# A change to a kernel

A Trainium2 kernel in raw Bass. Each change is traced through the code before it is run; then its result is given, and at the end why.

## The inputs

From the reference program:

~~~python
kernel_name = 'mk_flamingo_gated_d4_seqx_r8_15da02'
~~~

The reference program's inputs, by name, type and shape:

~~~text
x: float32 [4, 256, 256]
ctx_512: float32 [4, 256, 64]
g_xattn: float32 [4]
g_ffn: float32 [4]
L0_xattn_W_k: float32 [64, 64]
L0_xattn_b_k: float32 [64]
L0_xattn_ln_gamma: float32 [256]
L0_xattn_ln_beta: float32 [256]
L0_ffn_router_w: float32 [256, 64]
L0_ffn_router_bias: float32 [64]
L0_ffn_wg: float32 [64, 256, 64]
L0_ffn_wu: float32 [64, 256, 64]
L0_ffn_wd: float32 [64, 64, 256]
L0_ffn_swg: float32 [2, 256, 256]
L0_ffn_swu: float32 [2, 256, 256]
L0_ffn_swd: float32 [2, 256, 256]
L1_ffn_ln1_w: float32 [256]
L1_ffn_ln2_w: float32 [256]
L1_ffn_Wq: float32 [256, 256]
L1_ffn_Wk: float32 [256, 256]
L1_ffn_Wv: float32 [256, 256]
L1_ffn_Wo: float32 [256, 256]
L1_ffn_A: float32 [256, 16]
L1_ffn_B: float32 [16, 1024]
L1_ffn_W_in_base: float32 [1024, 256]
L1_ffn_W_up_base: float32 [1024, 256]
L1_ffn_W_down: float32 [256, 1024]
L2_xattn_W: float32 [1, 128]
L2_xattn_b: float32 [1]
L2_ffn_w1: float32 [1024, 256]
L2_ffn_b1: float32 [1024]
L2_ffn_ln_g: float32 [1024]
L2_ffn_ln_b: float32 [1024]
L2_ffn_w2: float32 [256, 1024]
L2_ffn_b2: float32 [256]
L3_xattn_Wc: float32 [256, 256]
L3_xattn_bc: float32 [256]
L3_ffn_gamma: float32 [256]
L3_ffn_beta: float32 [256]
L3_ffn_mu: float32 [256, 16, 128]
L3_ffn_scale: float32 [1]
L3_ffn_W1: float32 [16, 256, 64]
L3_ffn_b1: float32 [16, 64]
L3_ffn_W2: float32 [16, 64, 256]
L3_ffn_b2: float32 [16, 256]
~~~

## The kernel

This version passes the check below. Parts that the changes do not touch are left out, as marked.

~~~python
from collections import namedtuple
from contextlib import ExitStack
import numpy as np
import concourse.bass as bass
from concourse import mybir
P = 128
ALU = mybir.AluOpType
ACT = mybir.ActivationFunctionType
F32 = mybir.dt.float32
FR = mybir.dt.float32r
BF16 = mybir.dt.bfloat16
I32 = mybir.dt.int32
AX = mybir.AxisListType.X
B, N, D = 4, 256, 256
# ... lines 15 to 89 left out
def flamingo(nc, I, out):
    with ExitStack() as ctx:
# ... lines 92 to 117 left out
        identb = sb("identb", [P, P], BF16)
        ones = sb("ones", [P, P])
        sel = sb("sel", [96, 16, P], BF16)
        mask_q = sb("mask_q", [P, NT, N], BF16)
        mask_t = sb("mask_t", [P, NT, N], BF16)
# ... lines 123 to 227 left out
        qT = sb("qT", [P, 4, 8, N], BF16)
        kTf = sb("kTf", [99, 4, 8, N], BF16)
# ... lines 230 to 305 left out
        Room = namedtuple("Room", "qT prob otr qst mx mr mst mT rc xn left")
        ROOM = {"A": Room(qT=qT, prob=prob, otr=otr, qst=qst, mx=mx, mr=mr, mst=mstr, mT=mT, rc=rc, xn=xn, left=left),
                "C": Room(qT=qTc, prob=probc, otr=otrc, qst=qstc, mx=mxc, mr=mrc, mst=mstc, mT=mTc, rc=rcc, xn=xnc,
                          left=leftc)}
        def key_operand(L, b, s, h, rows, keys):
# ... lines 311 to 314 left out
            return kTf[rows, s % 4, h % 8, keys]
# ... lines 316 to 356 left out
        def _(sp):
# ... lines 358 to 397 left out
            def stage_load(to, n, cols, sem):
                W(to[:, :].rearrange("p (o i) -> p o i", i=cols),
# ... lines 400 to 424 left out
            def maxima_to_rows(stream, s):
# ... lines 426 to 428 left out
                if L == "l1x":
                    for e in range(2):
                        W(t.qT[64 * e + 48:64 * e + 51, s % 4, 0:4, :], t.mT[12 * e:12 * e + 12, s % 2, :])\
                            .then_inc(S(f"landed{s % 2}"), 16)
                else:
                    W(t.qT[96:99, s % 4, :, :], t.mT[0:24, s % 2, :]).then_inc(S(f"landed{s % 2}"), 16)
# ... lines 435 to 466 left out
        def _(pe):
# ... lines 468 to 472 left out
            def keep_clock(k, n):
                for _ in range(n):
                    mm(bank[k][:, :], identb[:, :], mask_q[:, :, :], start=True, stop=True, skip_group_check=True)
# ... lines 476 to 539 left out
            def down(k, h, u, pair, last_pair=False):
# ... lines 541 to 543 left out
                for m in range(DC):
                    for j, (w, v) in enumerate(((wh, hhi), (wl, hhi), (wh, hlo))):
                        last = mm(bank[2 * m + h][:, :], w[k % 2][:, 2, m * P:(m + 1) * P], v[h][:, :],
                                  start=False, stop=last_pair and j == 2, skip_group_check=True)
# ... lines 548 to 551 left out
            for h in range(HALVES):
                for m in range(DC):
                    mm(bank[2 * m + h][:, :], zero_w[:, :], mask_q[:, :, :], start=True, stop=False,
                       skip_group_check=True)
# ... lines 556 to 581 left out
            for g, (srcs, dst) in enumerate(PREP + PREPB):
# ... lines 583 to 588 left out
                for j, src in enumerate(srcs):
                    if g < len(PREP):
                        last = pe.transpose(bank[g % 4][:, j * P:(j + 1) * P], src, ident[:, :])
                    else:
                        last = pe.transpose(bankb[g % 4][:, j * P:(j + 1) * P], src, identb[:, :])
                last.then_inc(once("prep_made"), 1)
            g = len(PREP + PREPB)
            pe.wait_ge(once("prep_done"), g - 3)
            for m in range(DC):
                for cc in range(DC):
                    last = mm(bank[g % 4][:, m * R:(m + 1) * R], wo[:, cc, m * P:(m + 1) * P], am[:, cc, :],
                              start=cc == 0, stop=cc == DC - 1)
            last.then_inc(once("wa_made"), 1)
            pe.wait_ge(once("prepared"), 1)
            pe.wait_ge(once("prep_done"), len(PREP + PREPB))
            def attention(stream):
                groups, t = GROUPS[stream], ROOM[stream]
                used = [-1]
                def take(key):
                    r, full, half = of_use(stream, key)
                    assert r == used[0] + 1
                    used[0] = r
                    if r >= 2:
                        pe.wait_ge(S(f"left{r % 2}"), r // 2)
                    return full, half
                def has_left(key):
                    r, _, _ = of_use(stream, key)
                    pe.wait_ge(S(f"left{r % 2}"), r // 2 + 1)
                def turn_queries(s, m):
                    L, b, g = groups[s]
                    if m == 0:
                        pe.wait_ge(S("q_parts"), s + 1)
                    _, to = take(("q", s, m))
                    if L == "l1x":
                        src = t.qst[:, s % 2, :].rearrange("p (i h d) -> p i h d", i=NT, d=64)
                        for u in range(4):
                            for i in range(NT):
                                last = pe.transpose(to[:, u * N + i * P:u * N + (i + 1) * P], src[:, i, 2 * u:2 * u + 2, :],
                                                    identb[:, :])
                    else:
                        src = t.qst[:, s % 2, 0:NT * 8 * 48].rearrange("p (i h d) -> p i h d", i=NT, d=48)
                        for j in range(4):
                            for i in range(NT):
                                for strip, c in enumerate((0, 16, 16)):
                                    last = pe.transpose(to[32 * strip:32 * strip + 32, j * N + i * P:j * N + (i + 1) * P],
                                                        src[:, i, 4 * m + j, c:c + 32], identb[:, :])
                    last.then_inc(S("made"), 1)
                def turn_keys(s, m):
                    L, b, g = groups[s]
                    if m == 0:
                        pe.wait_ge(S("kx_parts" if L != "l1f" else "kf_parts"), b + 1 if L != "l1f" else s - FIRST[L, 0] + 1)
                    _, to = take(("k", s, m))
                    for j in range(4):
                        for i in range(NT):
                            dst = slice(j * N + i * P, j * N + (i + 1) * P)
                            if L == "l1x":
                                last = pe.transpose(to[:, dst], kstx[:, i, 4 * m + j, :], identb[:, :])
                            else:
                                src = kstc if L == "l3x" else kstf[:, s % 2, :].rearrange("p (i h d) -> p i h d", i=NT, d=48)
                                for strip, c in enumerate((16, 0, 16)):
                                    last = pe.transpose(to[32 * strip:32 * strip + 32, dst], src[:, i, 4 * m + j, c:c + 32],
                                                        identb[:, :])
                    last.then_inc(S("made"), 1)
                def by_query(s, k):
                    L, b, g = groups[s]
                    n = tiles_before(stream, s) + k
                    to = bank[n % 3]
                    if k == 0:
                        has_left(("q", s, 0))
                        if L == "l1f" or g == 0:
                            has_left(("k", s, 0))
                            if L == "l1x":
                                has_left(("k", s, 1))
                    if L != "l1x" and k == (1 if L == "l1f" else 2):
                        has_left(("q", s, 1))
                        if L == "l1f":
                            has_left(("k", s, 1))
                    if n >= 3:
                        pe.wait_ge(S("maxed"), n - 2)
                    if L == "l1f":
                        i = 0 if k < 2 else 1
                        if i == 0:
                            mm(to[:, :], identb[:, :], mask_q[:, 0:1, 0:P].broadcast_to([P, 4, P]), start=True, stop=False,
                               skip_group_check=True)
                            for j in range(4):
# ... lines 674 to 681 stand in the diff
                                          start=False, stop=True, skip_group_check=True)
                    else:
                        i, j = k // 4, k % 4
                        for f in range(2):
                            if L == "l1x":
                                rows, u = slice(64 * (j % 2), 64 * (j % 2) + 48), 2 * (j // 2) + f
                            else:
                                rows, u = slice(0, 96), 2 * j + f
                            last = mm(to[:, f * N:(f + 1) * N], t.qT[rows, s % 4, u, i * P:(i + 1) * P],
                                      key_operand(L, b, s, 8 * g + 2 * j + f, rows, slice(0, N)), start=True, stop=True,
                                      skip_group_check=True)
                    last.then_inc(S("q_scores"), 1)
                def turn_maxima(s):
                    L, b, g = groups[s]
                    pe.wait_ge(S("max_parts"), s + 1)
                    _, to = take(("m", s))
                    for i in range(NT):
                        last = pe.transpose(to[0:24, i * P:(i + 1) * P], t.mst[:, s % 2, i, :], identb[:, :])
                    last.then_inc(S("made"), 1)
                def by_key(s, k):
                    L, b, g = groups[s]
                    n = tiles_before(stream, s) + k
                    to = bank[3 + n % 2]
                    if k == 0:
                        pe.wait_ge(S(f"landed{s % 2}"), maxima_landed(stream, s))
                        if s == FIRST.get(("l1f", 0)) or L == "l3x" and s == 0:
                            pe.wait_ge(S("key_ones"), 4 if L == "l1f" else 1)
                    if n >= 2:
                        pe.wait_ge(S("probs"), n - 1)
# ... lines 711 to 718 stand in the diff
                        else:
                            mm(to[:, :], identb[:, :], mask_t[:, 1:2, P:N].broadcast_to([P, 4, P]), start=True, stop=False,
                               skip_group_check=True)
                            for j in range(4):
                                h = 4 * (k - 4) + j
                                last = mm(to[:, j * P:(j + 1) * P], kTf[0:99, s % 4, h, P:N], t.qT[0:99, s % 4, h, P:N],
                                          start=False, stop=True, skip_group_check=True)
                    else:
                        ti, j = k // 4, k % 4
                        if L == "l1x":
                            rows, u = slice(64 * (j % 2), 64 * (j % 2) + 51), 2 * (j // 2)
                        else:
                            rows, u = slice(0, 99), 2 * j
                        last = mm(to[:, :], key_operand(L, b, s, 8 * g + 2 * j, rows, slice(ti * P, (ti + 1) * P)),
                                  t.qT[rows, s % 4, u:u + 2, :], start=True, stop=True, skip_group_check=True)
                    last.then_inc(S("scores"), 1)
                def weighted(s, ti):
                    L, b, g = groups[s]
                    half = tiles_of(L) // 2 if L != "l1f" else 4
                    pe.wait_ge(S("probs"), tiles_before(stream, s) + (half if ti == 0 else tiles_of(L)))
                    if ti == 0:
                        if s == FIRST[L, b]:
                            pe.wait_ge(S("vx" if L != "l1f" else "vf"), b + 1)
                        if s > 0:
                            pe.wait_ge(S("oT"), s)
                    to = bank[5]
                    for e in range(2 if L == "l1f" else 1):
                        for j in range(4):
                            strip, h = slice(32 * j, 32 * j + 32), 2 * j + e
                            v = value_operand(L, b, ti, 8 * g + h)
                            if L != "l1f":
                                last = mm(to[strip, :], v, t.prob[4 * ti + j][:, :], start=ti == 0, stop=ti == 1,
                                          skip_group_check=True)
                            elif ti == 0:
                                last = mm(to[strip, e * N:(e + 1) * N], v, t.prob[j][:, e * N:(e + 1) * N], start=e == 0,
                                          stop=False, skip_group_check=True)
                            else:
                                last = mm(to[strip, e * N + P:(e + 1) * N], v, t.prob[4 + h // 4][:, h % 4 * P:(h % 4 + 1) * P],
                                          start=False, stop=True, skip_group_check=True)
                    last.then_inc(S("pv"), 1)
                def rows_again(s):
                    pe.wait_ge(S("oT"), s + 1)
                    to, _ = take(("o", s))
                    for e in range(2):
                        for i in range(NT):
                            last = pe.transpose(to[:, (2 * e + i) * P:(2 * e + i + 1) * P],
                                                t.otr[:, s % 2, e * N + i * P:e * N + (i + 1) * P], ident[:, :])
                    last.then_inc(S("made"), 1)
                def turn_rows(b, which):
                    pe.wait_ge(S("l1f_in"), 2 * b + which + 1)
                    to, _ = take(("t", b, which))
                    four_transposes(pe, to, (tmp, qr)[which], ident[:, :]).then_inc(S("made"), 1)
                def queries_and_keys(b, i, cc):
                    if i == 0 and cc == 0:
                        has_left(("t", b, 0))
                    if cc == 0:
                        take(("qk", b, i))
                    _, to, _ = of_use(stream, ("qk", b, i))
                    last = mm(to[:, :], xT[:, cc, i * P:(i + 1) * P], wqkvT[:, cc, 0:512], start=cc == 0, stop=cc == 1)
                    if cc == 1:
                        last.then_inc(S("made"), 1)
                def values(b, i):
                    if i == 0:
                        take(("v", b))
                    _, to, _ = of_use(stream, ("v", b))
                    for cc in range(DC):
                        last = mm(to[:, i * D:(i + 1) * D], xT[:, cc, i * P:(i + 1) * P], wqkvT[:, cc, 512:768],
                                  start=cc == 0, stop=cc == 1)
                    if i == 1:
                        last.then_inc(S("made"), 1)
                def turn_attended(b):
                    pe.wait_ge(S("at_done"), 2 * b + 2)
                    to, _ = take(("at", b))
                    four_transposes(pe, to, at_c[:, b % 2, :, :], ident[:, :]).then_inc(S("made"), 1)
                def project(b):
                    has_left(("at", b))
                    to, _ = take(("proj", b))
                    for i in range(NT):
                        for cc in range(DC):
                            last = mm(to[:, i * D:(i + 1) * D], atTc[:, cc, i * P:(i + 1) * P], wcT[:, cc, :],
                                      start=cc == 0, stop=cc == 1)
                    last.then_inc(S("made"), 1)
                there = USES[stream]
# ... lines 802 to 896 left out
            def turn_slot_parts():
                pe.wait_ge(S("mu_parts"), 1)
                pe.transpose(bankb[7][0:96, 0:P], mst[:, 0, :, :], identb[:, :]).then_inc(S("mu_partsT_ps"), 1)
# ... lines 900 to 926 left out
            with pe.Fori(0, B // 2) as b:
# ... lines 928 to 936 left out
                for i in range(T0):
                    for cc in range(DC):
                        last = pe.transpose(bankb[0][:, cc * 512 + i * P:cc * 512 + i * P + P], q1[:, i, cc * P:(cc + 1) * P],
                                            identb[:, :])
# ... lines 941 to 952 left out
                for i in range(T0):
                    pe.wait_ge(S("l2f_q2"), i + 1)
                    for f in range(F1 // P):
                        last = pe.transpose(bankb[3 + i][:, f * P:(f + 1) * P], q2[:, i, f * P:(f + 1) * P], identb[:, :])
# ... lines 957 to 968 left out
            with pe.Fori(0, B) as b:
# ... lines 970 to 998 left out
                for i in range(NT):
                    last = pe.transpose(bankb[6][0:96, i * P:(i + 1) * P], mst[:, i, :, :], identb[:, :])
# ... lines 1001 to 1011 left out
                pe.transpose(bankb[2][0:96, 0:P], mst[:, 0, :, :], identb[:, :]).then_inc(S("slot_partsT_ps"), 1)
# ... lines 1013 to 1057 left out
        def _(act):
# ... lines 1059 to 1115 left out
            def attention(stream):
# ... lines 1117 to 1129 left out
                def queries(s, m):
                    if groups[s][0] == "l1x":
                        leaves(("q", s, 0), t.qT[:, s % 4, 0:4, :], lambda full, half: half[:, :])
                    else:
                        leaves(("q", s, m), t.qT[0:96, s % 4, 4 * m:4 * m + 4, :], lambda full, half: half[0:96, :])
# ... lines 1135 to 1277 left out
        def _(dve):
# ... lines 1279 to 1321 left out
            step(V.tensor_copy(sel[:, :, :], heads.unsqueeze(2).broadcast_to([96, 16, P])))
# ... lines 1323 to 1326 left out
            with dve.Fori(0, B // 2) as b:
# ... lines 1328 to 1336 left out
                tt(kv[:, :, :], bank[2][:, 0:T0 * CD].rearrange("p (i d) -> p i d", i=T0),
                   bk_row[:, :].unsqueeze(1).broadcast_to([P, T0, CD]), ALU.add).then_inc(S("kv"), 1)
# ... lines 1339 to 1355 left out
                step(tt(lb0[:, :, 0:E], lg0[:, :, :], rb[:, :].unsqueeze(1).broadcast_to([P, T0, E]), ALU.add),
# ... lines 1357 to 1366 left out
                step(*[tt(ct2[:, :, k, :], ct0[:, :, :], st[:, 4:8].unsqueeze(2).broadcast_to([P, T0, E]), ALU.mult)
# ... lines 1368 to 1418 left out
            step(V.tensor_copy(l2wj[:, 1:P], l2wj[:, 0:1].broadcast_to([CD, P - 1])))
# ... lines 1420 to 1423 left out
            def attention(step, stream):
# ... lines 1425 to 1429 left out
                def operands(s, key):
                    L, b, g = groups[s]
                    m, place = key[2], slice(4 * key[2], 4 * key[2] + 4)
                    if key[0] == "q":
                        out_, rows = t.qT[0:96, s % 4, place, :], slice(0, 96)
# ... lines 1435 to 1441 left out
                    else:
                        out_, rows = kTf[0:96, s % 4, place, :], slice(0, 96)
# ... lines 1444 to 1462 left out
                def results(s):
# ... lines 1464 to 1469 left out
                    if L == "l1x":
                        o = full[:, :].rearrange("p (f i v e d) -> p f i v e d", f=2, i=NT, v=2, e=2)
                        w = t.rc[:, :].rearrange("p (f i v e) -> p f i v e", f=2, i=NT, v=2)
                        step(*[tt(at[:, i, 64 * g:64 * g + 64].rearrange("p (v f e d) -> p f v e d", v=2, f=2, e=2)[:, f],
                                  o[:, f, i, :, :, 0:HD], w[:, f, i, :, :].unsqueeze(3).broadcast_to([P, 2, 2, HD]), ALU.mult)
                               for i in range(NT) for f in range(2)])
                    else:
                        o = full[:, :].rearrange("p (e i j d) -> p e i j d", e=2, i=NT, j=4)
                        w = t.rc[:, :].rearrange("p (e i j) -> p e i j", e=2, i=NT)
                        step(*[tt(at[:, i, 128 * g:128 * g + 128].rearrange("p (j e d) -> p e j d", e=2, d=HD),
                                  o[:, :, i, :, 0:HD], w[:, :, i, :].unsqueeze(3).broadcast_to([P, 2, 4, HD]), ALU.mult)
# ... lines 1481 to 1578 left out
            def scale_slots(ch):
                dve.wait_ge(S("mu_spread"), ch + 1)
                m = mun[:, :, ch * 512:(ch + 1) * 512]
                tt(m, m, bank[6 + ch % 2][:, :].unsqueeze(1).broadcast_to([P, DC, 512]), ALU.mult).then_inc(S("mu_normed"), 1)
# ... lines 1583 to 1675 left out
            with dve.Fori(0, B) as b:
# ... lines 1677 to 1704 left out
                def less_row_max(g):
                    tt(lT[:, 2 * g:2 * g + 2, :], bank[g][:, :].rearrange("p (e t) -> p e t", e=2),
                       rbc[:, :].unsqueeze(1).broadcast_to([P, 2, N]), ALU.add).then_inc(S("lT_less_max"), 1)
# ... lines 1708 to 1721 left out
                for ch in range(4):
                    dve.wait_ge(S("slot_max_all"), ch + 1)
                    lc = lg[:, :, ch * 512:(ch + 1) * 512]
                    tt(lc, lc, bank[4 + ch][:, :].unsqueeze(1).broadcast_to([P, NT, 512]), ALU.add).then_inc(S("logits_less_max"), 1)
                for ch in range(4):
# ... lines 1727 to 1730 left out
                    step(tt(h, up[:, :, 0:SH], cmr[:, es].unsqueeze(2).broadcast_to([P, 4, SH]), ALU.mult))
# ... lines 1732 to 1746 left out
        def _(pool):
# ... lines 1748 to 1754 left out
            step(G.tensor_copy(identb[:, :], ident[:, :]))
# ... lines 1756 to 1758 left out
            step(G.memset(mask_q[:, :, :], 0.0))
            select(mask_q[:, :, :], ALU.is_ge, MASKED, 0, [[P, NT], [-1, N]])
            step(G.memset(mask_t[:, :, :], 0.0))
            select(mask_t[:, :, :], ALU.is_ge, MASKED, 0, [[-P, NT], [1, N]], -1)
# ... lines 1763 to 1818 left out
            def attention(step, stream):
                groups, t = GROUPS[stream], ROOM[stream]
                def six_parts(slots, v, order):
# ... lines 1822 to 1826 left out
                    step(G.tensor_tensor(slots[:, l], rest, slots[:, m], ALU.subtract),
                         *[G.tensor_copy(slots[:, to], slots[:, fro]) for to, fro in copies])
# ... lines 1829 to 1896 left out
                def rows_in(b):
                    pool.wait_ge(S("l1f_xn"), b + 1)
                    for which, (w, dst) in enumerate((("L1_ffn_ln1_w", tmp), ("L1_ffn_ln2_w", qr))):
                        if b > 0:
                            pool.wait_ge(S("made"), of_use(stream, ("t", b - 1, which))[0] + 1)
                        step(G.tensor_tensor(dst[:, :, :], xnf[:, :, :], rowsD[w][:, :].unsqueeze(1).broadcast_to([P, NT, D]),
# ... lines 1903 to 1907 left out
                for sl in range(-4, S_ + 1):
# ... lines 1909 to 1920 left out
                    if stream == "A" and 1 <= sl <= 4:
                        if sl == 1:
                            pool.wait_ge(once("prepared"), 1)
                        step(G.memset(kTf[96:99, sl - 1, :, :], 1.0))
# ... lines 1925 to 1972 left out
~~~

## The check

Each version is built for the chip and then run in the instruction-level simulator with its race detector on. The run must end, and the outputs must be finite and agree with the reference within bounds. A version can fail by a data race, a semaphore race, a deadlock, NaN or inf, wrong values, a read of memory that it has not written, or a refusal by the build. The simulator fills memory that was never written with NaN and refuses most reads of bytes that still belong to an earlier tile.

## Change 1, to the kernel above

~~~diff
--- before.py
+++ after.py
@@ -674,8 +674,8 @@
                                 last = mm(to[:, j * P:(j + 1) * P], t.qT[0:96, s % 4, 4 * k + j, 0:P],
                                           kTf[0:96, s % 4, 4 * k + j, 0:P], start=False, stop=True, skip_group_check=True)
                         else:
-                            mm(to[:, :], identb[:, :], mask_q[:, 1:2, :].broadcast_to([P, 2, N]), start=True, stop=False,
-                               skip_group_check=True)
+                            mm(to[:, :].rearrange("p (f n) -> p f n", f=2)[:, :, P:N], identb[:, :],
+                               mask_q[:, 1:2, P:N].broadcast_to([P, 2, P]), start=True, stop=False, skip_group_check=True)
                             for f in range(2):
                                 h = 2 * (k - 2) + f
                                 last = mm(to[:, f * N:(f + 1) * N], t.qT[0:96, s % 4, h, P:N], kTf[0:96, s % 4, h, :],
@@ -711,8 +711,8 @@
                     if L == "l1f":
                         ti = 0 if k < 4 else 1
                         if ti == 0:
-                            mm(to[:, :], identb[:, :], mask_t[:, 0:1, :].broadcast_to([P, 2, N]), start=True, stop=False,
-                               skip_group_check=True)
+                            mm(to[:, :].rearrange("p (f n) -> p f n", f=2)[:, :, 0:P], identb[:, :],
+                               mask_t[:, 0:1, 0:P].broadcast_to([P, 2, P]), start=True, stop=False, skip_group_check=True)
                             for f in range(2):
                                 last = mm(to[:, f * N:(f + 1) * N], kTf[0:99, s % 4, 2 * k + f, 0:P],
                                           t.qT[0:99, s % 4, 2 * k + f, :], start=False, stop=True, skip_group_check=True)
~~~

### Trace

1. The diff has two hunks, both in the `"l1f"` masked tiles on the PE.
   - Hunk 1, `by_query`, `i == 1` branch (k from 2): the identity matmul that seeds the mask now writes columns P:N of each of two head blocks. Before, it wrote all 512 columns. Touched: `to = bank[n % 3]`, `mask_q[:, 1:2, P:N]`.
   - Hunk 2, `by_key`, `ti == 0` branch (k < 4): the seed now writes columns 0:P of each block. Touched: `to = bank[3 + n % 2]`, `mask_t[:, 0:1, 0:P]`.
   - No semaphore, count or buffer size changes.

2. Shapes, hunk 1. `to[:, :].rearrange("p (f n) -> p f n", f=2)` splits 512 columns into 2 × 256, and `[:, :, P:N]` gives [128, 2, 128]. That covers columns 128..255 and 384..511. The moving operand `mask_q[:, 1:2, P:N]` is [128, 1, 128], broadcast to [128, 2, 128]. Both sides hold 256 elements per partition. In hunk 2 the output is columns 0..127 and 256..383, again 256 against 256. Both stay inside one 2 KiB bank of 512 fp32.

3. Is a strided PSUM output legal for a matmul? The partition dim is still dim 0, and the later dims step 256 and 1 inside the row. The Trainium skill's PSUM page describes a strided output as setting bits only on the columns it addresses, so the form exists on the chip. It warns of slower access for non-contiguous patterns, but the runs here are 128 long. The `mm` helper's body is left out. Printed calls already pair a 2-D output with a 3-D moving operand; the new form has equal rank on both sides.

4. What did the dropped mask columns hold, hunk 1? `select(mask_q[:, :, :], ALU.is_ge, MASKED, 0, [[P, NT], [-1, N]])` runs after a memset to 0.0. The `select` helper is not printed; the call form implies p + 128·i − n ≥ 0 keeps zero. For i = 1 and n = 0: p + 128. For n = 127: p + 1. Both are ≥ 0 for every p, so columns 0:P are all zero. At n = 128 the value is p, kept; at n = 129 and p = 0 it is −1, masked, and this column lies in the part still seeded.

5. Dropped columns, hunk 2: `[[-P, NT], [1, N]], -1` gives −p − 128·ti + n. For ti = 0, n = 128 and p = 127 it is 1; for n = 255 it is larger. Columns P:N are zero. The triangle in 0:P remains seeded.

6. Who initialises the unseeded columns? The score matmuls have `start=False`. Trip k = 2, f = 0: the seed with `start=True` clears the bits of the whole bank on all four quadrants, then sets bits for 128..255 and 384..511. The f = 0 matmul writes `to[:, 0:256]`. Bits at 0..127 are clear, so it overwrites; bits at 128..255 are set, so it adds to the mask. For f = 1, columns 256..383 are overwritten and 384..511 accumulate. Trips k = 3 and k = 5 (heads 2, 3 and 6, 7) repeat this, each with a fresh seed.

7. Same for hunk 2, k = 0: the seed sets 0..127 and 256..383. f = 0 adds at 0..127 and overwrites 128..255; f = 1 adds at 256..383 and overwrites 384..511. At k = 3 heads 6 and 7 do likewise. Could stale data or NaN of a first-used bank survive? A clear bit means overwrite element by element, so neither enters the sum.

8. Could f = 0 disturb f = 1's seed? It has no start and writes disjoint columns. Its `stop=True` has no effect on bits per the Trainium skill's PSUM page. Seed and scores all cover 128 output partitions, so no inactive row of a quadrant arises.

9. Order against readers. The seed follows `pe.wait_ge(S("maxed"), n - 2)` for n ≥ 3 in `by_query`, and `pe.wait_ge(S("probs"), n - 1)` for n ≥ 2 in `by_key`. At n = 3 the bank last used by tile 0 needs maxed ≥ 1; at n = 2, tile 0 needs probs ≥ 1. Both waits stand before the changed line. The increment stays on the last score matmul, and matmuls complete in program order, so the reader sees all 512 columns written.

10. Group checks: all three matmuls carry `skip_group_check=True`. Masks are read under the same names and in sub-ranges of the former reads, so whatever wait covered them still does.

11. Forecast: the riskiest access is the score matmul spanning columns of mixed bit state. The bank-wide clear by `start=True`, with per-column accumulate or overwrite, closes it, and the skipped mask values are zero. No fault is found; what remains is the unseen `mm` helper's view of a 3-D output.

Verdict before the run: it passes the check (chance of passing: 93 in 100).

### Result

The version passed the check. It also gave the right result on a Trainium2 chip.

## Why change 1 passed

A near version produced NaN or inf:

~~~text
NonfiniteError: dt.float32@bank3_set:[[512, 128], [1, 512]]_acted has 126 nonfinite elements, 0.1922607421875%
~~~

From that version to this one:

~~~diff
--- before.py
+++ after.py
@@ -675,11 +675,10 @@
                                           kTf[0:96, s % 4, 4 * k + j, 0:P], start=False, stop=True, skip_group_check=True)
                         else:
+                            mm(to[:, :].rearrange("p (f n) -> p f n", f=2)[:, :, P:N], identb[:, :],
+                               mask_q[:, 1:2, P:N].broadcast_to([P, 2, P]), start=True, stop=False, skip_group_check=True)
                             for f in range(2):
                                 h = 2 * (k - 2) + f
-                                mm(to[:, f * N:(f + 1) * N], t.qT[0:96, s % 4, h, P:N], kTf[0:96, s % 4, h, :],
-                                   start=True, stop=False, skip_group_check=True)
-                            last = mm(to[:, :].rearrange("p (f n) -> p f n", f=2)[:, :, P:N], identb[:, :],
-                                      mask_q[:, 1:2, P:N].broadcast_to([P, 2, P]), start=False, stop=True,
-                                      skip_group_check=True)
+                                last = mm(to[:, f * N:(f + 1) * N], t.qT[0:96, s % 4, h, P:N], kTf[0:96, s % 4, h, :],
+                                          start=False, stop=True, skip_group_check=True)
                     else:
                         i, j = k // 4, k % 4
@@ -713,10 +712,9 @@
                         ti = 0 if k < 4 else 1
                         if ti == 0:
+                            mm(to[:, :].rearrange("p (f n) -> p f n", f=2)[:, :, 0:P], identb[:, :],
+                               mask_t[:, 0:1, 0:P].broadcast_to([P, 2, P]), start=True, stop=False, skip_group_check=True)
                             for f in range(2):
-                                mm(to[:, f * N:(f + 1) * N], kTf[0:99, s % 4, 2 * k + f, 0:P], t.qT[0:99, s % 4, 2 * k + f, :],
-                                   start=True, stop=False, skip_group_check=True)
-                            last = mm(to[:, :].rearrange("p (f n) -> p f n", f=2)[:, :, 0:P], identb[:, :],
-                                      mask_t[:, 0:1, 0:P].broadcast_to([P, 2, P]), start=False, stop=True,
-                                      skip_group_check=True)
+                                last = mm(to[:, f * N:(f + 1) * N], kTf[0:99, s % 4, 2 * k + f, 0:P],
+                                          t.qT[0:99, s % 4, 2 * k + f, :], start=False, stop=True, skip_group_check=True)
                         else:
                             mm(to[:, :], identb[:, :], mask_t[:, 1:2, P:N].broadcast_to([P, 4, P]), start=True, stop=False,
~~~

Each bank here holds two heads of 256 columns, and one seed covers only half of each. The code puts that seed first with `start=True`, then both score matmuls with `start=False`. The Trainium skill's PSUM page gives the rule: `start=True` clears the bits of the whole bank over the quadrants written, and a later matmul with `start=False` adds where a bit is set and overwrites where it is clear. So scores add onto the seeded columns and overwrite the others. The dropped mask columns are zero, as inferred from the `select` patterns.

The near version issued scores first, each with `start=True`. The second head's start cleared the first head's bits, so the closing mask matmul with `start=False` overwrote the first head's scores on 128 columns instead of adding. In `by_query` the row maximum then misses those scores. A maximum that is too small likely lets the exponential in `by_key` overflow, which fits `bank3_set` with `_acted`: `by_key` uses `bank[3 + n % 2]`. The message does not name the columns or the function. The same order in `by_key` replaces first-head scores with mask values; alone that would give wrong weights, not run separately.

The trace in hindsight. The forecast was right. Steps 6 and 7 decided it: a bank-wide clear at the seed, then add or overwrite per column. Step 8 excludes a later clear, since neither score matmul starts again; that is exactly the clear the near version had. Steps 4 and 5 rested on the left-out `select` helper, and steps 3 and 11 left the `mm` helper's handling of a 3-D output open. The build and simulator accept that output, and the correct result agrees with the dropped columns being zero; the chip run agrees too.

To carry over. When a mask seed is narrowed to part of a PSUM bank shared by two heads, check that the bank's only `start=True` comes first, that later scores use `start=False`, and that the unseeded mask columns are zero.
